# A change to a kernel

A Trainium2 kernel in raw Bass. Each change is traced through the code before it is run; then its result is given, and at the end why.

## The inputs

From the reference program:

~~~python
kernel_name = 'mk_sandwich_d1_jaxref_r8_e53ea6'
~~~

The reference program's inputs, by name, type and shape:

~~~text
L0_attn_x: float32 [8, 1024, 128]
L0_attn_Wq: float32 [1024, 128]
L0_attn_Wk: float32 [1024, 128]
L0_attn_Wv: float32 [2048, 128]
L0_attn_Wb: float32 [16, 128]
L0_attn_Wa: float32 [16, 128]
L0_attn_A_log: float32 [16]
L0_attn_dt_bias: float32 [16]
L0_attn_Wo: float32 [128, 2048]
L0_attn_conv_q: float32 [1024, 4]
L0_attn_conv_k: float32 [1024, 4]
L0_attn_conv_v: float32 [2048, 4]
L0_ffn_W_r: float32 [128, 128]
L0_ffn_W_k: float32 [128, 128]
L0_ffn_W_v: float32 [128, 128]
L0_ffn_mu_r: float32 [128]
L0_ffn_mu_k: float32 [128]
~~~

## The kernel

This version passes the check below. Parts that the changes do not touch are left out, as marked.

~~~python
import numpy as np
import concourse.bass as bass
from concourse import mybir
from contextlib import ExitStack
F32 = mybir.dt.float32
ALU = mybir.AluOpType
ACT = mybir.ActivationFunctionType
P = 128
NB = 8
T = 1024
D = 128
H = 16
# ... lines 13 to 16 left out
NC = T // C
# ... lines 18 to 21 left out
NT = T // P
# ... lines 23 to 27 left out
HALF = ((0, 64), (64, 128))
# ... lines 29 to 32 left out
K_ID, K_LE, K_GT, K_BD, K_ONE, K_MGT, K_MLE, K_XI = 0, 128, 256, 384, 512, 640, 704, 768
# ... lines 34 to 51 left out
        self.sem, self.per = sem, per
# ... lines 53 to 55 left out
def build(nc, x, wtab, wo, wab, hcol, cst, wf, mu, out):
    with ExitStack() as ctx:
        def sb(name, cols, dt=F32):
            return ctx.enter_context(nc.sbuf_tensor(name, [P, cols], dt))
        def sig(name, per=1):
            return Signal(ctx.enter_context(nc.semaphore(name)), per)
# ... lines 62 to 67 left out
        acc5 = accT[:].rearrange("p (j e q d) -> p j e q d", j=NT, e=2, q=4)
# ... lines 69 to 78 left out
        BD = {n: sb(n, NB * P) for n in ("KB", "QG", "PT", "NM", "Z", "X0", "X", "Y", "KT")}
        Vt = sb("Vt", NB * P)
        Rr = sb("Rr", NB * P)
# ... lines 82 to 100 left out
        def bd(n):
            return BD[n][:].rearrange("p (b c) -> p b c", b=NB)
        ps = ctx.enter_context(nc.psum_tensor("ps", [P, 8 * 512], F32))
        def bank(i, n=1):
            return ps[:, i * 512:(i + n) * 512]
        def kc(o, n=P):
            return k_all[:, o:o + n]
        ident = kc(K_ID)
        unit = lambda t, b: t[:, b * P:(b + 1) * P]
# ... lines 110 to 119 left out
        stats = sig("stats")
# ... lines 121 to 132 left out
        xt = [KBuf for KBuf in (BD["KB"], BD["QG"])]
        xn = [BD["PT"], BD["NM"]]
        wab_s = cv[:, 0:64]
        la = Vt
        be = Rr
        tmp = [U, S]
        x_tok = x.rearrange("b (j p) d -> b p j d", p=P)
        pairs = [(b // 2, b % 2) for b in range(NB)]
        with nc.Block() as block:
            @block.sync
            def _(sp):
# ... lines 144 to 148 left out
                for b in range(NB):
                    if b >= 2:
                        sp.wait_ge(x_free.sem, b - 1)
                    sp.dma_start(xt[b % 2][:].rearrange("p (j d) -> p j d", j=NT), x_tok[b]).then_inc(xt_in[b % 2].sem, 16)
            @block.gpsimd
            def _(pool):
# ... lines 155 to 160 left out
                for n in ("Z", "X0", "X", "Y", "KT"):
                    nc.gpsimd.memset(BD[n][:], 0.0).then_inc(bd_zero.sem, 1)
# ... lines 163 to 167 left out
                for n in ("KB", "QG", "PT", "NM"):
                    nc.gpsimd.memset(BD[n][:], 0.0).then_inc(bd_zero.sem, 1)
                pool.wait_ge(bd_zero.sem, len(BD))
            @block.vector
            def _(dve):
                chain = [0]
                def then(ins):
                    chain[0] += 1
                    ins.then_inc(dchain.sem, 1)
                    dve.wait_ge(dchain.sem, chain[0])
                for b in range(NB):
                    src = xt[b % 2][:].rearrange("p (j d) -> p j d", j=NT)
                    dst = xn[b % 2][:].rearrange("p (j d) -> p j d", j=NT)
                    dve.wait_ge(xt_in[b % 2].sem, 16 * (b // 2 + 1))
                    st = small[:, 0:6 * NT].rearrange("p (j k) -> p j k", j=NT)
                    ag = small[:, 64:64 + 2 * NT].rearrange("p (j k) -> p j k", j=NT)
                    for j in range(NT):
                        last = nc.vector.bn_stats(st[:, j, :], src[:, j, :])
                    then(last)
                    for j in range(NT):
                        last = nc.vector.bn_aggr(ag[:, j, :], st[:, j, :])
                    last.then_inc(stats.sem, 1)
                    dve.wait_ge(rstd_s.sem, b + 1)
                    then(nc.vector.reciprocal(small[:, 96:96 + NT], small[:, 88:88 + NT]))
                    if b >= 2:
                        dve.wait_ge(xn_tr.sem, b - 1)
                    for j in range(NT):
                        last = nc.vector.tensor_scalar(dst[:, j, :], src[:, j, :], ag[:, j, 0:1], small[:, 96 + j:97 + j],
                                                       ALU.subtract, ALU.mult)
                        if j == NT - 1:
# ... lines 198 to 201 left out
                raw = bank(0, 4).rearrange("p (n k) -> p n k", k=16)
                for hp in range(HP):
                    nc.vector.tensor_scalar(la[:, hp * P:(hp + 1) * P], raw[:, :, hp], hc[:, hp:hp + 1], None, ALU.add)
# ... lines 205 to 207 left out
                then(nc.vector.tensor_scalar(tmp[0][:], la[:], 0.0, None, ALU.max))
                dve.wait_ge(a_step.sem, 1)
                then(nc.vector.tensor_tensor(tmp[0][:], tmp[0][:], tmp[1][:], ALU.add))
                for hp in range(HP):
                    last = nc.vector.tensor_scalar(la[:, hp * P:(hp + 1) * P], tmp[0][:, hp * P:(hp + 1) * P],
                                                   hc[:, 8 + hp:9 + hp], -1.0, ALU.mult, ALU.mult)
                then(last)
                la4 = la[:].rearrange("p (h c b) -> p h c b", h=HP, c=NC)
                nc.vector.memset(la4[0:1, :, 0, :], RESET)
                then(nc.vector.memset(la4[64:65, :, 0, :], RESET))
                dve.sem_inc(v_step.sem, 1)
                then(nc.vector.tensor_scalar(be[:], be[:], 1.0, None, ALU.add))
                then(nc.vector.reciprocal(tmp[1][:], be[:]))
                then(nc.vector.tensor_scalar(be[:], tmp[1][:], 2.0, None, ALU.mult))
# ... lines 222 to 225 left out
                nc.vector.tensor_scalar(tp[:, :, 8:16], v8(be), -1.0, None, ALU.mult)
                dve.wait_ge(cexp.sem, 1)
                nc.vector.scalar_tensor_tensor(tr[:, :, 0:4], v8(tmp[0])[:, :, 0:4], -1.0, v8(be)[:, :, 0:4], ALU.mult, ALU.mult)
                dve.wait_ge(cexp.sem, 2)
                nc.vector.scalar_tensor_tensor(tr[:, :, 4:8], tr[:, :, 4:8], -1.0, v8(be)[:, :, 4:8], ALU.mult, ALU.mult)
                then(nc.vector.memset(S[:], 0.0))
            @block.scalar
            def _(act):
                act.wait_ge(zeroed.sem, 6)
                for b in range(NB):
                    act.wait_ge(stats.sem, b + 1)
                    ag = small[:, 64:64 + 2 * NT].rearrange("p (j k) -> p j k", j=NT)
                    nc.scalar.activation(small[:, 88:88 + NT], ag[:, :, 1], ACT.Sqrt, bias=eps[:, 0:1]).then_inc(rstd_s.sem, 1)
                    act.wait_ge(xn_tr.sem, b + 1)
                    nc.scalar.activation(xnT3[:, b, HALO:HALO + T], bank(4 + 2 * (b % 2), 2), ACT.Copy).then_inc(xn_ev.sem, 1)
# ... lines 241 to 243 left out
                def then(ins):
                    steps[0] += 1
                    ins.then_inc(rstd_v.sem, 1)
                    act.wait_ge(rstd_v.sem, steps[0])
                then(nc.scalar.activation(tmp[1][:], la[:], ACT.Abs))
                then(nc.scalar.activation(tmp[1][:], tmp[1][:], ACT.Exp, scale=-1.0))
                then(nc.scalar.activation(tmp[1][:], tmp[1][:], ACT.Ln, bias=1.0))
                then(nc.scalar.activation(hc[:, 8:16], hc[:, 8:16], ACT.Exp))
                nc.scalar.activation(be[:], be[:], ACT.Exp, scale=-1.0).then_inc(a_step.sem, 1)
                tp = tabP[:].rearrange("p (n k) -> p n k", k=24)
                tr = tabR[:].rearrange("p (n k) -> p n k", k=16)
                p8 = lambda i: bank(i, 2).rearrange("p (n k) -> p n k", k=8)
                act.wait_ge(cum.sem, 1)
                nc.scalar.activation(tmp[0][:], bank(0, 2), ACT.Exp).then_inc(cexp.sem, 1)
                p4 = lambda i: bank(i).rearrange("p (n k) -> p n k", k=4)
# ... lines 259 to 263 left out
            def _(pe):
                pe.wait_ge(c_in.sem, C_IN)
                for b in range(NB + 1):
                    if b < NB:
# ... lines 268 to 270 left out
                        for j in range(NT):
                            last = nc.tensor.transpose(unit(ps, 16 + 8 * (b % 2) + j), unit(xn[b % 2], j), ident)
                        last.then_inc(xn_tr.sem, 1)
                    if b:
                        pe.wait_ge(xn_ev.sem, b)
                        for c in range(NC):
                            for h in range(2):
                                o = (c * NB + b - 1) * 16
                                last = nc.tensor.matmul(ps[64 * h:64 * h + 64, o:o + 16],
# ... lines 280 to 285 left out
                for k in range(2):
                    nc.tensor.matmul(bank(k), kc(K_LE), la[:, k * 512:(k + 1) * 512], start=True, stop=True)
                    nc.tensor.matmul(bank(4 + k), kc(K_BD), la[:, k * 512:(k + 1) * 512], start=True, stop=True)
                nc.tensor.matmul(bank(2), kc(K_GT), la3[:, :, 0:4], start=True, stop=True)
                for a, z in HALF:
                    up = slice(64 - a, 128 - a)
                    nc.tensor.matmul(bank(3)[up], k_all[a:z, K_GT + a:K_GT + z], la3[a:z, :, 4:8], start=True, stop=True)
                    last = nc.tensor.matmul(bank(6)[up], k_all[a:z, K_LE + a:K_LE + z], la3[a:z, :, 4:8], start=True, stop=True)
# ... lines 294 to 378 left out
        pj = bank(0, 2).rearrange("p (b t) -> p b t", b=NB)
# ... lines 380 to 384 left out
        osq = BD["KB"]
        yt = (half(BD["X"], 1), half(BD["Y"], 1))
# ... lines 387 to 405 left out
        def pair(bk, o=0):
            return bank(bk, 2).rearrange("p (g n) -> p g n", g=2)[:, :, o:o + 4 * C]
        def tiny(bk):
            return bank(bk, 2).rearrange("p (g n) -> p g n", g=2)[:, :, 0:4]
# ... lines 410 to 424 left out
        def pe_dec(pe, n):
            pe.wait_ge(lm_ok.sem, lm_ok.at(n))
            pe.sem_inc(pe_go.sem, 1)
            for i, o in enumerate((K_LE, K_GT)):
                for cls in range(2):
                    for a, z in HALF:
                        c = (PB["dec"] + cls) * 512 + i * 4 * C
                        last = nc.tensor.matmul(ps[place(cls, a), c:c + 4 * C], k_all[a:z, o + a:o + z],
                                                Lm[a:z, i * 512 + cls * 4 * C:i * 512 + (cls + 1) * 4 * C], start=True, stop=True)
            last.then_inc(dec_mm.sem, 1)
        def pe_nk(pe, n):
            pe.wait_ge(sq_k.sem, sq_k.at(n))
            pe.sem_inc(pe_go.sem, 1)
            for i in range(4):
                for cls in range(2):
                    for a, z in HALF:
                        last = nc.tensor.matmul(ps[place(cls, a), (PB["nk"] + cls) * 512 + i:(PB["nk"] + cls) * 512 + i + 1],
# ... lines 442 to 444 left out
        def pe_nq(pe, n):
            pe.wait_ge(sq_q.sem, sq_q.at(n))
            pe.sem_inc(pe_go.sem, 1)
            for i in range(4):
                for h, (a, z) in enumerate(HALF):
                    last = nc.tensor.matmul(ps[:, (PB["nq"] + h) * 512 + i:(PB["nq"] + h) * 512 + i + 1],
                                            sq_qt[a:z, i * P:(i + 1) * P], k_all[a:z, K_BD + a:K_BD + a + 1], start=True, stop=True)
            last.then_inc(nq_mm.sem, 1)
        def pe_gram_k(pe, n):
            pe.wait_ge(silu_k.sem, silu_k.at(n))
            pe.sem_inc(pe_go.sem, 1)
            for i in range(4):
                for cls in range(2):
                    for a, z in HALF:
                        kb = blk64(sl, CLASSES[cls][i], a)
                        last = nc.tensor.matmul(ps[place(cls, a), col64(PB["gk"], cls, i)], kb, kb, start=True, stop=True)
            last.then_inc(gram_k.sem, 1)
        def pe_gram_p(pe, n):
# ... lines 463 to 465 left out
            for i in range(4):
                for cls in range(2):
                    for a, z in HALF:
                        last = nc.tensor.matmul(ps[place(cls, a), col64(PB["gp"], cls, i)], blk64(sl, CLASSES[cls][i], a),
                                                blk64(half(sl, 1), CLASSES[cls][i], a), start=True, stop=True)
            last.then_inc(gram_p.sem, 1)
        def pe_ktr(pe, n):
            pe.wait_ge(silu_k.sem, silu_k.at(n))
            pe.sem_inc(pe_go.sem, 1)
            for i in range(4):
                for cls in range(2):
                    for a, z in HALF:
                        last = nc.tensor.matmul(ps[place(cls, a), col64(PB["ktr"], cls, i)], blk64(sl, CLASSES[cls][i], a),
                                                k_all[a:z, K_ID + a:K_ID + z], start=True, stop=True)
            last.then_inc(k_tr.sem, 1)
        def pe_vtr(pe, m):
            pe.wait_ge(silu_v.sem, silu_v.at(m))
            for b in range(NB):
                last = nc.tensor.transpose(unit(ps, 4 * PB["vtr"] + b), sv[:, b * P:(b + 1) * P], ident)
            last.then_inc(v_tr.sem, 1)
        def pe_y(pe, m, l):
# ... lines 487 to 492 left out
            for i in range(4):
                for cls in range(2):
                    for a, z in HALF:
                        b = CLASSES[cls][i]
                        last = nc.tensor.matmul(ps[place(cls, a), col64(PB["y1" if l else "y0"], cls, i)], blk64(BD["NM"], b, a),
                                                blk64(BD["Z"], b, a), start=True, stop=True)
            last.then_inc(y_mm.sem, 1)
        def pe_x(pe, m):
            pe.wait_ge(z_ok.sem, z_ok.at(m, 1))
            pe.sem_inc(pe_go.sem, 1)
            for i in range(4):
                for cls in range(2):
                    for a, z in HALF:
                        last = nc.tensor.matmul(ps[place(cls, a), col64(PB["x"], cls, i)], blk64(BD["Z"], CLASSES[cls][i], a),
                                                k_all[a:z, K_ID + a:K_ID + z], start=True, stop=True)
            last.then_inc(x_mm.sem, 1)
        def pe_z(pe, m, l):
# ... lines 510 to 515 left out
            for i in range(4):
                for cls in range(2):
                    for a, z in HALF:
                        b = CLASSES[cls][i]
                        q = place(cls, a)
                        last = nc.tensor.matmul(ps[a:z, col64(PB["z1" if l else "z0"], cls, i)],
                                                BD["X" if l else "X0"][q, b * C:(b + 1) * C],
                                                BD["Y"][q, b * C:(b + 1) * C], start=True, stop=True)
            last.then_inc(z_mm.sem, 1)
        def pe_ks(pe, m):
# ... lines 526 to 530 left out
            for i in range(4):
                for cls in range(2):
                    for a, z in HALF:
                        b = CLASSES[cls][i]
                        last = nc.tensor.matmul(ps[place(cls, a), col128(PB["ks"], cls, i)], blk64(sl, b, a), unit(S, b)[a:z],
                                                start=True, stop=True)
            last.then_inc(ks_mm.sem, 1)
        def pe_u(pe, m, g):
# ... lines 539 to 541 left out
            for i in range(4):
                for a, z in HALF:
                    b = CLASSES[g][i]
                    last = nc.tensor.matmul(ps[a:z, col128(PB["u"], g, i)], blk64(BD["Z"], b, a), unit(Rr, b)[a:z],
                                            start=True, stop=True)
            last.then_inc(u_mms[g].sem, 1)
        def o_cols(h, b, d):
            return ps[d:d + 64, (PB["o"] + h) * 512 + b * C:(PB["o"] + h) * 512 + (b + 1) * C]
        def o_part(b, st, cls):
            for h, (a, z) in enumerate(HALF):
                for d in (0, 64):
                    if st:
                        last = nc.tensor.matmul(o_cols(h, b, d), S[a:z, b * P + d:b * P + d + 64], blk64(BD["QG"], b, a),
                                                start=(b == 0), stop=False)
                    else:
                        last = nc.tensor.matmul(o_cols(h ^ cls, b, d), U[a:z, b * P + d:b * P + d + 64], blk64(BD["PT"], b, a),
# ... lines 558 to 579 left out
        def pe_ds(pe, m):
# ... lines 581 to 584 left out
            for i in range(4):
                for cls in range(2):
                    for a, z in HALF:
                        b = CLASSES[cls][i]
                        last = nc.tensor.matmul(ps[place(cls, a), col128(PB["ds"], cls, i)], blk64(BD["KT"], b, a), unit(U, b)[a:z],
                                                start=True, stop=True)
            last.then_inc(ds_mm.sem, 1)
        def pe_ms(pe, m):
            pe.wait_ge(osq_ok.sem, osq_ok.at(m))
            pe.sem_inc(pe_go.sem, 1)
            for h in range(2):
                for i in range(4):
                    last = nc.tensor.matmul(ps[:, (PB["ms"] + h) * 512 + i:(PB["ms"] + h) * 512 + i + 1],
                                            osq[:, h * 512 + i * P:h * 512 + (i + 1) * P], kc(K_ONE, 1), start=True, stop=True)
            last.then_inc(ms_mm.sem, 1)
        def pe_wo(pe, m):
# ... lines 601 to 603 left out
            for h in range(2):
                for i in range(4):
                    last = nc.tensor.matmul(ps[:, col128(PB["wo"], h, i)], oo[:, h * 512 + i * P:h * 512 + (i + 1) * P],
                                            wo_s[:, h * D:(h + 1) * D], start=True, stop=True)
            last.then_inc(wo_mm.sem, 1)
        def act_tap0(act, n, j):
# ... lines 610 to 617 left out
            nc.scalar.activation(cv4[:, j], pj[:, :, 0:C], ACT.Copy, scale=tap(j, 0)).then_inc(tap0[j].sem, 1)
        def act_exp(act, n):
# ... lines 620 to 623 left out
            nc.scalar.activation(ex[:, 0:1024].rearrange("p (i g n) -> p g i n", i=2, g=2),
                                 bank(PB["dec"], 2).rearrange("p (g i n) -> p g i n", g=2, i=2), ACT.Exp).then_inc(dec_ex.sem, 1)
# ... lines 626 to 633 left out
        def act_sq_k(act, n):
# ... lines 635 to 637 left out
            nc.scalar.activation(sq_kt, half(sl, 0), ACT.Square).then_inc(sq_k.sem, 1)
# ... lines 639 to 650 left out
        def act_v(act, m):
# ... lines 652 to 656 left out
            for b in range(NB):
                last = nc.scalar.activation(unit(Vt, b), unit(ps, 4 * PB["vtr"] + b), ACT.Copy, scale=rv[:, b:b + 1])
            last.then_inc(v_ok.sem, 1)
        def act_x(act, m):
# ... lines 661 to 663 left out
            nc.scalar.activation(two(half(BD["X"], 0)), pair(PB["x"]), ACT.Copy).then_inc(x_ok.sem, 1)
        def act_y(act, m, l):
# ... lines 666 to 670 left out
            nc.scalar.activation(two(half(BD["Y"], 0)), pair(PB["y1" if l else "y0"]), ACT.Copy).then_inc(y_ok.sem, 1)
        def act_z1(act, m):
            act.wait_ge(z_mm.sem, z_mm.at(m))
            zp = pair(PB["z1"]).rearrange("p g (b c) -> p g b c", b=4)
            zs = two(half(BD["Z"], 0)).rearrange("p g (b c) -> p g b c", b=4)
# ... lines 676 to 678 left out
        def act_u(act, m, g):
# ... lines 680 to 683 left out
            nc.scalar.activation(half(U, g), bank(PB["u"] + g), ACT.Copy).then_inc(u_oks[g].sem, 1)
        def act_osq(act, m):
# ... lines 686 to 688 left out
            nc.scalar.activation(osq[:], bank(PB["o"], 2), ACT.Square).then_inc(osq_ok.sem, 1)
        def act_oc(act, m):
# ... lines 691 to 693 left out
            nc.scalar.activation(oo[:], bank(PB["o"], 2), ACT.Copy).then_inc(oc_ok.sem, 1)
        def act_yr(act, m):
# ... lines 696 to 699 left out
            for h in range(2):
                for i in range(4):
                    last = nc.scalar.activation(yt[h][:, i * D:(i + 1) * D], ps[:, col128(PB["wo"], h, i)], ACT.Copy,
                                                scale=ro[:, 4 * h + i:4 * h + i + 1])
# ... lines 704 to 709 left out
        def act_rv_exp(act, n):
            act.wait_ge(rv_ln.sem, rv_ln.at(n))
            nc.scalar.activation(rv, rv, ACT.Exp, scale=-0.5).then_inc(rv_ok.sem, 1)
# ... lines 713 to 715 left out
        def act_ro_exp(act, m):
            act.wait_ge(ro_ln.sem, ro_ln.at(m))
            nc.scalar.activation(ro, ro, ACT.Exp, scale=-0.5).then_inc(ro_ok.sem, 1)
# ... lines 719 to 724 left out
        def dve_conv(dve, n, j, lo=1, hi=TAPS):
            for k in range(lo, hi):
# ... lines 727 to 730 left out
                nc.vector.scalar_tensor_tensor(cv4[:, j], pj[:, :, k:k + C], tap(j, k), cv4[:, j],
                                               ALU.mult, ALU.add).then_inc(conv[j].sem, 1)
# ... lines 733 to 738 left out
        def dve_r2(dve, n):
# ... lines 740 to 743 left out
            nc.vector.reciprocal(r2, n2).then_inc(r2_ok.sem, 1)
        def dve_nqs(dve, n):
# ... lines 746 to 748 left out
            nc.vector.tensor_scalar(nqs.rearrange("p (g k) -> p g k", g=2), tiny(PB["nq"]), EPS_L2 * EPS_L2, EPS_RMS,
                                    ALU.max, ALU.mult).then_inc(nqs_ok.sem, 1)
        def dve_ro_in(dve, m):
# ... lines 752 to 755 left out
            nc.vector.tensor_tensor(ro.rearrange("p (g k) -> p g k", g=2), tiny(PB["ms"]),
                                    nqs.rearrange("p (g k) -> p g k", g=2), ALU.add).then_inc(ro_in.sem, 1)
        def dve_n(dve, n):
# ... lines 759 to 763 left out
            nc.vector.tensor_tensor(two(Nd[:]), pair(PB["gk"]), two(exN), ALU.mult).then_inc(nd_ok.sem, 1)
        def dve_p(dve, n):
# ... lines 766 to 769 left out
            nc.vector.tensor_tensor(two(half(BD["PT"], 0)), pair(PB["gp"]), two(exP), ALU.mult).then_inc(pt_ok.sem, 1)
        def dve_k(dve, n):
# ... lines 772 to 774 left out
            nc.vector.tensor_tensor(two(half(BD["KT"], 0)).rearrange("p g (b c) -> p g b c", b=4),
# ... lines 776 to 778 left out
                                    ALU.mult).then_inc(kt_ok.sem, 1)
# ... lines 780 to 784 left out
        def dve_sub(dve, n, lo, hi):
            for k in range(lo, hi):
                if k == 0:
# ... lines 788 to 790 left out
                    ins = nc.vector.tensor_tensor(prod, N16[:, 8:16, 0:8].rearrange("g a (o b) -> g a o b", o=1).to_broadcast([64, 8, 8, 8]),
                                                  X16[:, 0:8, 0:8].rearrange("g (o c) b -> g o c b", o=1).to_broadcast([64, 8, 8, 8]), ALU.mult)
                else:
                    dve.wait_ge(sub.sem, sub.at(n, k))
                if k == 1:
                    ins = nc.vector.tensor_reduce(WT.rearrange("g c a -> g a c"), prod, AX, ALU.add)
                elif k == 2:
                    ins = nc.vector.tensor_tensor(prod, X16[:, 8:16, 8:16].rearrange("g (o b) a -> g a o b", o=1).to_broadcast([64, 8, 8, 8]),
                                                  WT.rearrange("g (o c) b -> g o c b", o=1).to_broadcast([64, 8, 8, 8]), ALU.mult)
                elif k == 3:
                    ins = nc.vector.tensor_reduce(X16[:, 0:8, 8:16].rearrange("g c a -> g a c"), prod, AX, ALU.add)
                ins.then_inc(sub.sem, 1)
        def dve_z0(dve, m):
            dve.wait_ge(z_mm.sem, z_mm.at(m, 1))
            zp = pair(PB["z0"]).rearrange("p g (b c) -> p g b c", b=4)
            zs = two(half(BD["Z"], 0)).rearrange("p g (b c) -> p g b c", b=4)
# ... lines 807 to 810 left out
        def dve_r(dve, m, g):
# ... lines 812 to 816 left out
            for i in range(4):
                b = CLASSES[g][i]
                last = nc.vector.scalar_tensor_tensor(unit(Rr, b), ps[:, col128(PB["ks"], g, i)], cr[:, b:b + 1], unit(Vt, b),
                                                      ALU.mult, ALU.add)
            last.then_inc(r0r1[g].sem, 1)
        def dve_s(dve, m, g):
# ... lines 823 to 825 left out
            nc.vector.tensor_tensor(half(S, g), bank(PB["ds"] + g), half(Sg, g), ALU.add).then_inc(s_oks[g].sem, 1)
        def pool_lm(pool, n):
# ... lines 828 to 830 left out
            for i, o in enumerate((K_MGT, K_MLE)):
                last = nc.gpsimd.tensor_tensor(v3(Lm, i), over(kc(o, C), NB, C),
                                               tabP3[:, bass.ds(n, 1), 0:8].rearrange("p o b -> p b o").to_broadcast([P, NB, C]), ALU.mult)
            last.then_inc(lm_ok.sem, 1)
        def pool_bn(pool, n):
# ... lines 836 to 839 left out
            nc.gpsimd.tensor_tensor(row(bn), tabP3[:, bass.ds(n, 1), 8:16], row(r2), ALU.mult).then_inc(bn_ok.sem, 1)
        def pool_cr(pool, n):
# ... lines 842 to 846 left out
            nc.gpsimd.tensor_tensor(row(cr), tabR3[:, bass.ds(n, 1), 0:8], row(r2), ALU.mult).then_inc(cr_ok.sem, 1)
        def pool_sq_q(pool, n):
# ... lines 849 to 851 left out
            nc.gpsimd.tensor_tensor(sq_qt, half(sl, 1), half(sl, 1), ALU.mult).then_inc(sq_q.sem, 1)
        def pool_dmn(pool, n):
            pool.wait_ge(dec_ex.sem, dec_ex.at(n))
            pool.wait_ge(bn_ok.sem, bn_ok.at(n))
            nc.gpsimd.tensor_tensor(v3(ex, 0), v3(ex, 0), bcast(bn, C), ALU.mult).then_inc(dmn_ok.sem, 1)
        def pool_dmp(pool, n):
            pool.wait_ge(dec_ex.sem, dec_ex.at(n))
            nc.gpsimd.tensor_tensor(v3(ex, 1), v3(ex, 1), over(kc(K_MLE, C), NB, C), ALU.mult).then_inc(dmp_ok.sem, 1)
        def pool_sg(pool, m):
            for g in range(2):
# ... lines 862 to 865 left out
                nc.gpsimd.tensor_tensor(half(Sg, g).rearrange("p (b v) -> p b v", b=4), half(S, g).rearrange("p (b v) -> p b v", b=4),
                                        gam, ALU.mult).then_inc(sg_ok.sem, 1)
        def pool_acc(pool, m, h):
# ... lines 869 to 872 left out
            dst = acc3[:, bass.ds(m % NC, 1), :]
            nc.gpsimd.tensor_tensor(dst, dst, row(yt[h]), ALU.add).then_inc(acc_ok.sem, 1)
        def pool_nm(pool, n):
# ... lines 876 to 878 left out
            nc.gpsimd.tensor_tensor(v3(BD["NM"], 0), v3(Nd, 0), over(kc(K_MGT, C), NB, C), ALU.mult).then_inc(nm_ok.sem, 1)
        def pool_qg(pool, n):
# ... lines 881 to 884 left out
            nc.gpsimd.tensor_tensor(half(BD["QG"], 0), half(sl, 1), half(ex, 2), ALU.mult).then_inc(qg_ok.sem, 1)
# ... lines 886 to 891 left out
        def pool_elim(pool, n):
            pool.wait_ge(n_in.sem, n_in.at(n))
            pool.wait_ge(xi_ok.sem, xi_ok.at(n))
            for k in range(7):
# ... lines 896 to 901 left out
                else:
                    t = tmpE[0:64, 0:2 * r * c].rearrange("g (u j i) -> g u j i", u=2, j=c)
                    nc.gpsimd.tensor_tensor(t, NB8[:, :, c:8, k:c].rearrange("g u i o -> g u o i").to_broadcast([64, 2, c, r]),
                                            XB8[:, :, 0:c, k:c].to_broadcast([64, 2, c, r]), ALU.mult).then_inc(elim.sem, 1)
                    pool.wait_ge(elim.sem, elim.at(n, 2 * k))
                    nc.gpsimd.tensor_tensor(XB8[:, :, 0:c, c:8], XB8[:, :, 0:c, c:8], t, ALU.add).then_inc(elim.sem, 1)
# ... lines 908 to 924 left out
        def sp_g(sp, n):
# ... lines 926 to 928 left out
            for h, (a, z) in enumerate(HALF):
                sp.dma_start(half(ex, 2)[a:z], scrG[bass.ds(n, 1), h, :].to_broadcast([C, NB * C])).then_inc(g_in.sem, 16)
        def sp_gram(sp, n):
# ... lines 932 to 934 left out
            for h, (a, z) in enumerate(HALF):
# ... lines 936 to 952 left out
        def sp_z_in(sp, n):
# ... lines 954 to 957 left out
            for h, (a, z) in enumerate(HALF):
                sp.dma_start(v3(BD["Z"], 0)[a:z], rows(scrZ, h)).then_inc(z_in.sem, 16)
        def sp_x_in(sp, n):
# ... lines 961 to 963 left out
            for h, (a, z) in enumerate(HALF):
                sp.dma_start(v3(BD["X0"], 0)[a:z, 0:4], rows(scrX, h)[:, 0:4]).then_inc(x_in.sem, 16)
                sp.dma_start(v3(BD["X0"], 0)[other(a), 4:8], rows(scrX, h)[:, 4:8]).then_inc(x_in.sem, 16)
        def sp_start(sp):
            for h, n in enumerate(("X", "Y")):
                sp.wait_ge(g_cp.sem, g_cp.at(0, h + 1))
                sp.dma_start(scrG[:, h, :], half(BD[n], 1)).then_inc(g_out.sem, 16)
# ... lines 971 to 1151 left out
                dve_z0(dve, m)
            if n is not None:
                dve_conv(dve, n, 3)
        def pool_body(pool, l, m, n):
            if n is not None:
                pool_lm(pool, n)
            if m is not None:
                pool_qg(pool, m)
                pool_sq_q(pool, m)
            if n is not None:
                pool_bn(pool, n)
                pool_dmn(pool, n)
                pool_dmp(pool, n)
                pool_xi(pool, n)
                pool_cr(pool, n)
            if l is not None:
                pool_acc(pool, l, 0)
            if n is not None:
                pool_elim(pool, n)
                pool_nm(pool, n)
            if m is not None:
                pool_sg(pool, m)
            if l is not None:
                pool_acc(pool, l, 1)
        def program(eng, body):
            body(eng, None, None, 0)
            body(eng, None, 0, 1)
            body(eng, 0, 1, 2)
            with eng.Fori(1, STEPS - 3) as i:
                body(eng, i, i + 1, i + 2)
            body(eng, STEPS - 3, STEPS - 2, STEPS - 1)
            body(eng, STEPS - 2, STEPS - 1, None)
            body(eng, STEPS - 1, None, None)
        with nc.Block() as block:
            @block.sync
            def _(sp):
                sp_start(sp)
                program(sp, sp_body)
            @block.gpsimd
            def _(pool):
                pool.wait_ge(cexp.sem, 2)
                program(pool, pool_body)
            @block.scalar
            def _(act):
                act.preload_act_table_set("silu_and_others")
                act.wait_ge(g_tr.sem, g_tr.at(0))
                for h, n in enumerate(("X", "Y")):
                    nc.scalar.activation(v3(BD[n], 1), bank(4, 2).rearrange("p (b h t) -> p b h t", b=NB, h=2)[:, :, h, :],
                                         ACT.Copy).then_inc(g_cp.sem, 1)
                program(act, act_body)
            @block.vector
            def _(dve):
                program(dve, dve_body)
            @block.tensor
            def _(pe):
                for b in range(NB):
                    last = nc.tensor.transpose(unit(ps, 16 + b), tmp[0][:].rearrange("p (n b) -> p n b", b=NB)[:, :, b], ident)
                last.then_inc(g_tr.sem, 1)
                pe.wait_ge(g_cp.sem, g_cp.at(0))
                program(pe, pe_body)
        f_w = sig("f_w")
        f_zc = sig("f_zc")
        f_x = [sig("f_x0"), sig("f_x1")]
        f_out = [sig("f_out0"), sig("f_out1")]
        f_tr = sig("f_tr")
        f_st = [sig("f_st0"), sig("f_st1"), sig("f_st2")]
        f_sd = [sig("f_sd0"), sig("f_sd1"), sig("f_sd2")]
        f_nb = sig("f_nb")
        f_n0 = sig("f_n0")
        f_r1 = sig("f_r1")
        f_n1 = sig("f_n1")
        f_t1 = sig("f_t1")
        f_ev = sig("f_ev")
        f_wm = sig("f_wm")
        f_k = sig("f_k")
        f_rl = sig("f_rl")
        f_ka = sig("f_ka")
        f_r = sig("f_r")
        f_sg = sig("f_sg")
        f_v = sig("f_v")
# ... lines 1232 to 1240 stand in the diff
        wf_s = sq[:, 0:3 * P]
        wm = [sq[:, 384 + k * P:384 + (k + 1) * P] for k in range(4)]
        out_tok = out.rearrange("b (j p) d -> b p j d", p=P)
        t3 = lambda t: t[:].rearrange("p (j d) -> p j d", j=NT)
        st = [small[:, 48 * k:48 * k + 6 * NT].rearrange("p (j k) -> p j k", j=NT) for k in range(3)]
        ag = [small[:, 144 + 16 * k:160 + 16 * k].rearrange("p (j k) -> p j k", j=NT) for k in range(3)]
        sd = [small[:, 192 + 8 * k:200 + 8 * k] for k in range(3)]
        rs = [small[:, 216 + 8 * k:224 + 8 * k] for k in range(3)]
        nb = small[:, 240:248]
        mu1 = small[:, 248:250]
        with nc.Block() as block:
            @block.sync
            def _(sp):
# ... lines 1254 to 1263 stand in the diff
                    sp.wait_ge(f_out[k].sem, 16 * (NB // 2))
# ... lines 1265 to 1279 stand in the diff
                def then(ins):
                    chain[0] += 1
                    ins.then_inc(f_ch.sem, 1)
                    dve.wait_ge(f_ch.sem, chain[0])
                def stats(src, k):
                    for j in range(NT):
                        last = nc.vector.bn_stats(st[k][:, j, :], src[:, j, :])
                    then(last)
# ... lines 1288 to 1389 stand in the diff
                                                        start=(q == 0), stop=(q == 1))
                        last.then_inc(f_k.sem, 1)
                        for j in range(NT):
                            for q in range(2):
# ... lines 1394 to 1410 stand in the diff
    import concourse.bacc as bacc
    from concourse.bass_utils import run_bass_kernel_spmd
    f = lambda a: np.asarray(a)
    wk = f(L0_attn_Wk).reshape(HP, P, D)
    wq = f(L0_attn_Wq).reshape(HP, P, D)
    wv = f(L0_attn_Wv).reshape(HP, 2, P, D)
    w = np.stack([wk, wq, wv[:, 0], wv[:, 1]], 1)
    w = w.transpose(3, 0, 1, 2).reshape(D, HP, 2, 2 * P)
    ck = f(L0_attn_conv_k).reshape(HP, P, TAPS)
    cq = f(L0_attn_conv_q).reshape(HP, P, TAPS)
    cvw = f(L0_attn_conv_v).reshape(HP, 2, P, TAPS)
    taps = np.stack([ck, cq, cvw[:, 0], cvw[:, 1]], 1).transpose(2, 0, 1, 3).reshape(P, HP, 2, 2 * TAPS)
    wtab = np.concatenate([w, taps], 3)
    wo = f(L0_attn_Wo).reshape(D, HP, 2, DV).transpose(3, 1, 2, 0).reshape(DV, HP, 2 * D)
    wa = f(L0_attn_Wa).reshape(HP, 2, D).transpose(2, 1, 0)
    wb = f(L0_attn_Wb).reshape(HP, 2, D).transpose(2, 1, 0)
    wab = np.concatenate([np.concatenate([wa, wb], 2).reshape(D, 32), np.concatenate([wa, wb[:, ::-1]], 2).reshape(D, 32)], 1)
    col = lambda a: np.repeat(f(a).reshape(HP, 2).T, C, axis=0)
    hcol = np.concatenate([col(L0_attn_dt_bias), col(L0_attn_A_log)], 1)
    wf = np.concatenate([f(L0_ffn_W_r).T, f(L0_ffn_W_k).T, f(L0_ffn_W_v).T], 1)
    mu = np.stack([f(L0_ffn_mu_r), f(L0_ffn_mu_k)], 1)
    arrays = {"x": f(L0_attn_x), "wtab": wtab, "wo": wo, "wab": wab, "hcol": hcol, "cst": constants(), "wf": wf, "mu": mu}
    arrays = {k: np.ascontiguousarray(v) for k, v in arrays.items()}
    nc = bacc.Bacc("TRN2", target_bir_lowering=False, num_devices=1)
    args = [nc.dram_tensor(k, v.shape, mybir.dt.from_np(v.dtype), kind="ExternalInput").ap() for k, v in arrays.items()]
    out = nc.dram_tensor("out", (NB, T, D), F32, kind="ExternalOutput").ap()
    build(nc, *args, out)
    r = run_bass_kernel_spmd(nc, [arrays], core_ids=[0])
    return r.results[0]["out"]
~~~

## The check

Each version is built for the chip and then run in the instruction-level simulator with its race detector on. The run must end, and the outputs must be finite and agree with the reference within bounds. A version can fail by a data race, a semaphore race, a deadlock, NaN or inf, wrong values, a read of memory that it has not written, or a refusal by the build. The simulator fills memory that was never written with NaN and refuses most reads of bytes that still belong to an earlier tile.

## Change 1, to the kernel above

~~~diff
--- before.py
+++ after.py
@@ -1232,9 +1232,10 @@
         f_rg = sig("f_rg")
         f_n2 = sig("f_n2")
         f_y = sig("f_y")
+        f_r2 = sig("f_r2")
         f_ch = sig("f_ch")
         x_s = (BD["KB"], BD["QG"])
-        x1 = (BD["PT"], BD["NM"], BD["X0"])
+        x1 = (BD["PT"], BD["NM"], BD["X0"], Rr)
         yo = (BD["Z"], BD["X"])
         n1, ka, sg, rg = BD["Y"], U, S, oo
         hx = cv[:, 0:1 + T]
@@ -1254,10 +1255,12 @@
                 sp.dma_start(wf_s, wf).then_inc(f_w.sem, 16)
                 for b in range(2):
                     sp.dma_start(t3(x_s[b]), x_tok[b]).then_inc(f_x[b].sem, 16)
-                for b in range(NB):
-                    if b + 2 < NB:
-                        sp.wait_ge(f_r1.sem, b + 1)
-                        sp.dma_start(t3(x_s[b % 2]), x_tok[b + 2]).then_inc(f_x[b % 2].sem, 16)
+                for b in range(2, NB):
+                    sp.wait_ge(f_r1.sem, b - 1)
+                    sp.dma_start(t3(x_s[b % 2]), x_tok[b]).then_inc(f_x[b % 2].sem, 16)
+                    sp.wait_ge(f_y.sem, b - 1)
+                    sp.dma_start(out_tok[b - 2], t3(yo[b % 2])).then_inc(f_out[b % 2].sem, 16)
+                for b in range(NB - 2, NB):
                     sp.wait_ge(f_y.sem, b + 1)
                     sp.dma_start(out_tok[b], t3(yo[b % 2])).then_inc(f_out[b % 2].sem, 16)
                 for k in range(2):
@@ -1265,15 +1268,23 @@
             @block.gpsimd
             def _(pool):
                 nc.gpsimd.memset(hx[:, 0:1], 0.0).then_inc(f_zc.sem, 1)
-                for i in range(NB + 2):
-                    if i < NB:
-                        pool.wait_ge(f_n0.sem, i + 1)
-                        pool.wait_ge(f_x[i % 2].sem, 16 * (i // 2 + 1))
-                        nc.gpsimd.tensor_tensor(x1[i % 3][:], x1[i % 3][:], x_s[i % 2][:], ALU.add).then_inc(f_r1.sem, 1)
-                    if i >= 2:
-                        b = i - 2
+                for i in range(-2, NB + 1):
+                    if i + 2 < NB:
+                        b = i + 2
+                        pool.wait_ge(f_n0.sem, b + 1)
+                        pool.wait_ge(f_x[b % 2].sem, 16 * (b // 2 + 1))
+                        nc.gpsimd.tensor_tensor(x1[b % 4][:], x1[b % 4][:], x_s[b % 2][:], ALU.add).then_inc(f_r1.sem, 1)
+                    if i >= 1:
+                        b = i - 1
+                        pool.wait_ge(f_r2.sem, b + 1)
+                        if b >= 2:
+                            pool.wait_ge(f_out[b % 2].sem, 16 * (b // 2))
+                        for j in range(NT):
+                            last = nc.gpsimd.tensor_scalar(t3(yo[b % 2])[:, j, :], t3(rg)[:, j, :], ag[2][:, j, 0:1], rs[2][:, j:j + 1],
+                                                           ALU.subtract, ALU.mult)
+                        last.then_inc(f_n2.sem, 1)
                         pool.wait_ge(f_n2.sem, b + 1)
-                        nc.gpsimd.tensor_tensor(yo[b % 2][:], yo[b % 2][:], x1[b % 3][:], ALU.add).then_inc(f_y.sem, 1)
+                        nc.gpsimd.tensor_tensor(yo[b % 2][:], yo[b % 2][:], x1[b % 4][:], ALU.add).then_inc(f_y.sem, 1)
             @block.vector
             def _(dve):
                 chain = [0]
@@ -1288,102 +1299,108 @@
                     for j in range(NT):
                         last = nc.vector.bn_aggr(ag[k][:, j, :], st[k][:, j, :])
                     last.then_inc(f_st[k].sem, 1)
-                def norm(src, dst, k, done):
-                    for j in range(NT):
-                        last = nc.vector.tensor_scalar(dst[:, j, :], src[:, j, :], ag[k][:, j, 0:1], rs[k][:, j:j + 1],
-                                                       ALU.subtract, ALU.mult)
-                    last.then_inc(done.sem, 1)
                 dve.wait_ge(f_w.sem, 16)
                 then(nc.vector.tensor_scalar(mu1, muc[:], -1.0, 1.0, ALU.mult, ALU.add))
                 for k in range(2):
                     nc.vector.tensor_scalar(wm[2 * k], wf_s[:, k * P:(k + 1) * P], muc[:, k:k + 1], None, ALU.mult)
                     last = nc.vector.tensor_scalar(wm[2 * k + 1], wf_s[:, k * P:(k + 1) * P], mu1[:, k:k + 1], None, ALU.mult)
                 last.then_inc(f_wm.sem, 1)
-                for i in range(NB + 2):
-                    b = i - 1
-                    if i < NB:
-                        dve.wait_ge(f_tr.sem, i + 1)
+                for i in range(-2, NB + 1):
+                    if 0 <= i + 1 < NB:
+                        b = i + 1
+                        dve.wait_ge(f_r1.sem, b + 1)
+                        stats(t3(x1[b % 4]), 1)
+                    if i + 2 < NB:
+                        b = i + 2
+                        dve.wait_ge(f_tr.sem, b + 1)
                         stats(bank(0, 2).rearrange("p (j d) -> p j d", j=NT), 0)
-                        dve.wait_ge(f_sd[0].sem, i + 1)
+                        dve.wait_ge(f_sd[0].sem, b + 1)
                         then(nc.vector.reciprocal(rs[0], sd[0]))
                         nc.vector.scalar_tensor_tensor(nb, ag[0][:, :, 0], -1.0, rs[0], ALU.mult, ALU.mult).then_inc(f_nb.sem, 1)
-                    if i >= 2:
-                        dve.wait_ge(f_sd[2].sem, i - 1)
-                        then(nc.vector.reciprocal(rs[2], sd[2]))
-                        if i >= 4:
-                            dve.wait_ge(f_out[i % 2].sem, 16 * (i // 2 - 1))
-                        norm(t3(rg), t3(yo[i % 2]), 2, f_n2)
-                        dve.wait_ge(f_n2.sem, i - 1)
-                    if 0 < i <= NB:
-                        dve.wait_ge(f_v.sem, b + 1)
-                        dve.wait_ge(f_sg.sem, b + 1)
+                    if 0 <= i + 1 < NB:
+                        b = i + 1
+                        dve.wait_ge(f_sd[1].sem, b + 1)
+                        then(nc.vector.reciprocal(rs[1], sd[1]))
+                        if b:
+                            dve.wait_ge(f_t1.sem, b)
+                        for j in range(NT):
+                            last = nc.vector.tensor_scalar(t3(n1)[:, j, :], t3(x1[b % 4])[:, j, :], ag[1][:, j, 0:1], rs[1][:, j:j + 1],
+                                                           ALU.subtract, ALU.mult)
+                        last.then_inc(f_n1.sem, 1)
+                    if i >= 1:
+                        dve.wait_ge(f_sd[2].sem, i)
+                        nc.vector.reciprocal(rs[2], sd[2]).then_inc(f_r2.sem, 1)
+                    if 0 <= i < NB:
+                        dve.wait_ge(f_v.sem, i + 1)
+                        dve.wait_ge(f_sg.sem, i + 1)
+                        if i:
+                            dve.wait_ge(f_n2.sem, i)
                         nc.vector.tensor_tensor(rg[:], bank(4, 2), sg[:], ALU.mult).then_inc(f_rg.sem, 1)
-                        dve.wait_ge(f_rg.sem, b + 1)
+                        dve.wait_ge(f_rg.sem, i + 1)
                         stats(t3(rg), 2)
-                    if i < NB:
-                        dve.wait_ge(f_r1.sem, i + 1)
-                        stats(t3(x1[i % 3]), 1)
-                        dve.wait_ge(f_sd[1].sem, i + 1)
-                        then(nc.vector.reciprocal(rs[1], sd[1]))
-                        if i:
-                            dve.wait_ge(f_t1.sem, i)
-                        norm(t3(x1[i % 3]), t3(n1), 1, f_n1)
             @block.scalar
             def _(act):
                 def root(b, k):
                     act.wait_ge(f_st[k].sem, b + 1)
                     nc.scalar.activation(sd[k], ag[k][:, :, 1], ACT.Sqrt, bias=eps[:, 0:1]).then_inc(f_sd[k].sem, 1)
-                for i in range(NB + 1):
-                    b = i - 1
-                    if i < NB:
-                        root(i, 0)
-                    if i < NB:
-                        act.wait_ge(f_nb.sem, i + 1)
-                        if i >= 3:
-                            act.wait_ge(f_y.sem, i - 2)
-                        for j in range(NT):
-                            last = nc.scalar.activation(t3(x1[i % 3])[:, j, :], unit(ps, j), ACT.Identity,
-                                                        bias=nb[:, j:j + 1], scale=rs[0][:, j:j + 1])
-                        last.then_inc(f_n0.sem, 1)
-                    if i:
-                        act.wait_ge(f_k.sem, b + 1)
-                        if b:
-                            act.wait_ge(f_v.sem, b)
-                        nc.scalar.activation(ka[:], bank(4, 2), ACT.Relu).then_inc(f_rl.sem, 1)
-                        act.wait_ge(f_rl.sem, b + 1)
-                        nc.scalar.activation(ka[:], ka[:], ACT.Square).then_inc(f_ka.sem, 1)
-                        act.wait_ge(f_r.sem, b + 1)
-                        if b:
-                            act.wait_ge(f_rg.sem, b)
-                        nc.scalar.activation(sg[:], bank(6, 2), ACT.Sigmoid).then_inc(f_sg.sem, 1)
-                        root(b, 2)
-                    if i < NB:
-                        root(i, 1)
+                for i in range(-2, NB):
+                    if 0 <= i + 1 < NB:
+                        root(i + 1, 1)
+                    if i >= 0:
                         act.wait_ge(f_t1.sem, i + 1)
                         if i:
                             act.wait_ge(f_k.sem, i)
                             act.wait_ge(f_r.sem, i)
                         nc.scalar.activation(hx[:, 1:1 + T], bank(2, 2), ACT.Copy).then_inc(f_ev.sem, 1)
+                    if i + 2 < NB:
+                        b = i + 2
+                        root(b, 0)
+                        act.wait_ge(f_nb.sem, b + 1)
+                        if b >= 4:
+                            act.wait_ge(f_y.sem, b - 3)
+                        for j in range(NT):
+                            last = nc.scalar.activation(t3(x1[b % 4])[:, j, :], unit(ps, j), ACT.Identity,
+                                                        bias=nb[:, j:j + 1], scale=rs[0][:, j:j + 1])
+                        last.then_inc(f_n0.sem, 1)
+                    if i >= 0:
+                        act.wait_ge(f_k.sem, i + 1)
+                        if i:
+                            act.wait_ge(f_v.sem, i)
+                        nc.scalar.activation(ka[:], bank(4, 2), ACT.Relu).then_inc(f_rl.sem, 1)
+                        act.wait_ge(f_rl.sem, i + 1)
+                        nc.scalar.activation(ka[:], ka[:], ACT.Square).then_inc(f_ka.sem, 1)
+                        act.wait_ge(f_r.sem, i + 1)
+                        if i:
+                            act.wait_ge(f_rg.sem, i)
+                        nc.scalar.activation(sg[:], bank(6, 2), ACT.Sigmoid).then_inc(f_sg.sem, 1)
+                        root(i, 2)
             @block.tensor
             def _(pe):
                 pe.wait_ge(f_wm.sem, 1)
                 pe.wait_ge(f_zc.sem, 1)
-                for i in range(NB + 1):
-                    b = i - 1
-                    if i < NB:
+                for i in range(-2, NB):
+                    if i >= 0:
+                        pe.wait_ge(f_n1.sem, i + 1)
                         if i:
-                            pe.wait_ge(f_n0.sem, i)
-                        a, z = HALF[i % 2]
+                            pe.wait_ge(f_ev.sem, i)
+                        for j in range(NT):
+                            last = nc.tensor.transpose(unit(ps, 8 + j), unit(n1, j), ident)
+                        last.then_inc(f_t1.sem, 1)
+                    if i + 2 < NB:
+                        b = i + 2
+                        if b:
+                            pe.wait_ge(f_n0.sem, b)
+                        a, z = HALF[b % 2]
                         for g in range(2):
                             for e in range(2):
                                 last = nc.tensor.matmul(bank(g)[64 * e:64 * e + 64], k_all[a:z, K_ID + a:K_ID + z],
-                                                        acc5[a:z, 4 * g:4 * g + 4, e, i // 2, :], start=True, stop=True)
+                                                        acc5[a:z, 4 * g:4 * g + 4, e, b // 2, :], start=True, stop=True)
                         last.then_inc(f_tr.sem, 1)
-                    if i:
-                        pe.wait_ge(f_ev.sem, b + 1)
-                        if b:
-                            pe.wait_ge(f_rg.sem, b)
-                            pe.wait_ge(f_sg.sem, b)
+                    if i >= 0:
+                        pe.wait_ge(f_ev.sem, i + 1)
+                        if i:
+                            pe.wait_ge(f_rg.sem, i)
+                            pe.wait_ge(f_sg.sem, i)
                         for k in range(2):
                             for q in range(2):
                                 last = nc.tensor.matmul(bank(4 + k), wm[2 + q], hx[:, 1 - q + k * 512:1 - q + (k + 1) * 512],
@@ -1394,17 +1411,10 @@
                                 last = nc.tensor.matmul(unit(ps, 24 + j), hx[:, 1 - q + j * P:1 - q + (j + 1) * P], wm[q],
                                                         start=(q == 0), stop=(q == 1))
                         last.then_inc(f_r.sem, 1)
-                        pe.wait_ge(f_ka.sem, b + 1)
+                        pe.wait_ge(f_ka.sem, i + 1)
                         for j in range(NT):
                             last = nc.tensor.matmul(unit(ps, 16 + j), unit(ka, j), wf_s[:, 2 * P:3 * P], start=True, stop=True)
                         last.then_inc(f_v.sem, 1)
-                    if i < NB:
-                        pe.wait_ge(f_n1.sem, i + 1)
-                        if i:
-                            pe.wait_ge(f_ev.sem, i)
-                        for j in range(NT):
-                            last = nc.tensor.transpose(unit(ps, 8 + j), unit(n1, j), ident)
-                        last.then_inc(f_t1.sem, 1)
 def kernel(L0_attn_x, L0_attn_Wq, L0_attn_Wk, L0_attn_Wv, L0_attn_Wb, L0_attn_Wa, L0_attn_A_log, L0_attn_dt_bias,
            L0_attn_Wo, L0_attn_conv_q, L0_attn_conv_k, L0_attn_conv_v, L0_ffn_W_r, L0_ffn_W_k, L0_ffn_W_v,
            L0_ffn_mu_r, L0_ffn_mu_k):
~~~

### Trace

1. Hunks in order.
 - Names: `f_r2` is added, and `x1` grows to four buffers with `Rr`.
 - SP: the load/store loop becomes `range(2, NB)` plus a tail loop. It uses `f_r1`, `f_y`, `f_x`, `f_out`, `x_s` and `yo`.
 - Pool: the range becomes -2..8. The residual add runs for b=i+2. The third norm moves here from DVE and writes `yo`, incrementing `f_n2`.
 - DVE: `norm` is removed. Stats, reciprocals and the second norm are re-staged, and `f_r2` is produced.
 - ACT: range -2..7, with the hx copy moved ahead of the n0 evacuation; banks 0-1, 2-3, 4-7.
 - PE: range -2..7, with the n1 transposes moved first and the acc matmuls running two items ahead.

2. Names and buffers. `Rr` is `sb("Rr", NB * P)`, 1024 columns, the same size as the other `x1` members. Its first use here is for b=3: ACT writes all eight j slices, then `f_n0` is incremented. Pool adds in place only after `pool.wait_ge(f_n0.sem, b + 1)`. No read precedes the write. Reuse at b=4 is of `x1[0]`, after `act.wait_ge(f_y.sem, b - 3)`, which is `f_y` ≥ 1, the final add of item 0. Four buffers match that count.

3. Legality of the moved norm. On Pool, `tensor_scalar` reads `rg` (`oo`), `ag[2]` and `rs[2]`, and writes `yo`. `small` and `BD` are SBUF; `oo`'s allocation line is left out, but ACT's `oo[:]` copy and PE's use of slices of it as a matmul operand place it in SBUF. No PSUM operand reaches Pool.

4. Third-norm ordering. Does DVE overwrite `rg` or `ag[2]` while Pool reads them? DVE at i does `if i: dve.wait_ge(f_n2.sem, i)` before `rg` is rewritten. For i=1 that is `f_n2` ≥ 1, Pool's norm of item 0. `stats(t3(rg), 2)` follows that write, so `ag[2]` is covered as well. `rs[2]` is rewritten at i=2 for item 1, after the i=1 wait for `f_n2` ≥ 1. Pool reads after `pool.wait_ge(f_r2.sem, b + 1)`, and that reciprocal followed `f_sd[2]`, which followed `f_st[2]`. These accesses are ordered.

5. Now SP by hand. Before the loop, loads 0 and 1 are issued, bringing `f_x[0]` and `f_x[1]` to 16 each.
 - b=2: `sp.wait_ge(f_r1.sem, 1)`, load 2 into `x_s[0]`, taking `f_x[0]` to 32. Then `sp.wait_ge(f_y.sem, b - 1)`, value 1, then store 0.
 - b=3: `f_r1` ≥ 2, load 3 into `x_s[1]`, taking `f_x[1]` to 32. Then `f_y` ≥ 2, store 1.
 - b=7: `f_r1` ≥ 6, load 7, `f_y` ≥ 6, store 5.
 Load 3 is therefore placed behind the wait for `f_y` ≥ 1. The old loop at b=1 issued load 3 after `f_y` ≥ 1 as well, because b=0 there did load 2 and then waited for `f_y` ≥ 1.

6. Is the new Pool order compatible with that placement? Pool trips:
 - i=-2: add of item 0; needs `f_x[0]` ≥ 16. `f_r1`=1.
 - i=-1: add of item 1; needs `f_x[1]` ≥ 16. `f_r1`=2.
 - i=0: add of item 2; needs `f_x[0]` ≥ 32, from load 2, which SP issued after `f_r1` ≥ 1. `f_r1`=3. The second part is skipped, since `if i >= 1` is false.
 - i=1: first part, b=3: `pool.wait_ge(f_x[b % 2].sem, 16 * (b // 2 + 1))`, which is `f_x[1]` ≥ 32. Only load 3 supplies that.
 The second part of i=1 has b=0 and holds the first `.then_inc(f_y.sem, 1)`. It stands after the wait for load 3 in Pool's own program.

7. Could something else raise either semaphore? `f_x` is incremented only by the two initial loads and by `t3(x_s[b % 2])` in the SP loop. `f_y` is incremented only by Pool's final add. Both come from `sig`, and nothing outside this final section uses them in the printed lines; the whole SP and Pool bodies of the section are visible. The cycle is:
 - SP at b=2 waits for `f_y` ≥ 1 before reaching load 3.
 - Pool at i=1 waits for `f_x[1]` ≥ 32, which is load 3, before its first `f_y`.
 A wait on an engine's stream holds the instructions behind it; the Trainium skill describes each engine as having its own instruction stream and program counter, synchronized only through semaphores. Neither stream can pass.

8. Did the earlier order avoid it? The removed Pool loop at i=2 added item 2 and then finished item 0 (`b = i - 2`), raising `f_y` to 1 before i=3 asked for load 3. The new loop adds item 3 before finishing item 0, so the lookahead is three items while SP's loads run only two ahead of the stores. The old form was consistent and the new one is not.

9. Do the other engines reach that point cleanly?
 - PE i=-2,-1,0 writes items 0..2 into banks 0-1 by matmuls, items 1 and 2 after `f_n0` ≥ b.
 - DVE stats on banks 0-1 follow `f_tr`, and ACT follows `f_nb`.
 - At i=0, PE's n1 transposes wait for `f_n1` ≥ 1. DVE produces that at its i=-1, after `f_r1` ≥ 1 and `f_sd[1]` ≥ 1, the latter from ACT's `root(0, 1)` at i=-1. ACT issues that before the n0 pass of item 1, and DVE computes the item 0 stats first, so the orders agree.
 - Banks 2-3 are read by the hx copy after `f_t1` and rewritten after `f_ev`.
 - Banks 4-5 go from the k matmuls to Relu, through `f_ka` to the v matmuls, then to DVE after `f_v`. The next k matmuls wait for `f_rg`.
 - Banks 6-7 pass to Sigmoid after `f_r`, and the next r matmuls wait for `f_sg`.
 No conflict shows on the way.

10. DVE downstream of the stall: at i=2 it asks for `f_r1` ≥ 4 for item 3, which never arrives, so the other engines halt too. `f_out` waits for b ≥ 2 are never reached.

11. Weighing. The buffer rotation to four, the `rg`/`rs[2]` hand-off and the PSUM order hold in the steps above. The SP-Pool cycle of steps 5 to 7 depends on no timing and occurs on every schedule, with `f_y` at 0 and `f_x[1]` at 16. The forecast is that the run stops in the final section, with SP waiting to store item 0 and Pool waiting for the load of item 3.

Verdict before the run: it deadlocks (chance of passing: 2 in 100).

### Result

The version deadlocked.

~~~text
DeadlockException: Deadlock detected!
simulate(): machine quiescent with 31 timeline(s) still parked — deadlock:
  core 0 I-4581: parked on SemWait { wait: SyncWait { sync_type: semaphore, id: 237, ant_name: Some("f_y"), wait_mode: sem_ge_imm, wait_value: Some(1), wait_reg: None }, receive_overhead_ns: 0 }
  core 0 I-4622: parked on SemWait { wait: SyncWait { sync_type: semaphore, id: 212, ant_name: Some("f_x1"), wait_mode: sem_ge_imm, wait_value: Some(32), wait_reg: None }, receive_overhead_ns: 35 }
  core 0 I-4941: parked on SemWait { wait: SyncWait { sync_type: semaphore, id: 236, ant_name: Some("f_n2"), wait_mode: sem_ge_imm, wait_value: Some(1), wait_reg: None }, receive_overhead_ns: 7 }
[cut]
~~~

## Trying a fix

Steps 5 to 7 found this cycle: I-4581 is SP waiting for `f_y` 1, I-4622 is Pool waiting for `f_x1` 32, and I-4941 awaits `f_n2` 1; the message is then cut. Each load of item b must precede the wait for item b-3's store.

~~~diff
--- before.py
+++ after.py
@@ -1259,7 +1259,8 @@
                     sp.wait_ge(f_r1.sem, b - 1)
                     sp.dma_start(t3(x_s[b % 2]), x_tok[b]).then_inc(f_x[b % 2].sem, 16)
-                    sp.wait_ge(f_y.sem, b - 1)
-                    sp.dma_start(out_tok[b - 2], t3(yo[b % 2])).then_inc(f_out[b % 2].sem, 16)
-                for b in range(NB - 2, NB):
+                    if b >= 3:
+                        sp.wait_ge(f_y.sem, b - 2)
+                        sp.dma_start(out_tok[b - 3], t3(yo[(b - 3) % 2])).then_inc(f_out[(b - 3) % 2].sem, 16)
+                for b in range(NB - 3, NB):
                     sp.wait_ge(f_y.sem, b + 1)
                     sp.dma_start(out_tok[b], t3(yo[b % 2])).then_inc(f_out[b % 2].sem, 16)
~~~

Load 3 now needs only `f_r1` 2, and Pool's add of item b precedes its finish of item b-3 in the same order as SP. Eight stores remain, four per `f_out`, so the final wait of 64 is met. Store b-2 still precedes Pool's `f_out` wait for item b without a cycle. `x_s` stays guarded by `f_r1`. The remaining risk is a hidden fault in the re-staged loops or a left-out alias of `Rr`. Chance of passing: 88 in 100.

The patched version passed the check.

The run confirms that the cycle is gone in the simulator; the patched version was not run on a chip. The patch cures the fault, and the change's deeper lookahead stays whole. No store waits longer in order: Pool raises `f_y` to b - 2 only after `f_r1` has reached b + 1, past the b - 1 that load b asks for. The new tail, `range(NB - 3, NB)`, was not tested apart from the loop.

## Why change 1 failed

A wait holds back the later instructions of its own stream and, as the Trainium skill states, only semaphores tie one stream to another. So whatever Pool needs from SP before it raises `f_y` to a count must stand in SP's stream ahead of SP's wait for that count.

Before the change, Pool's order protected the same SP placement: at i=2 it finished item 0, before i=3 asked for load 3. The semaphore counts would be the same on a chip, so it would hang too (not run).

The trace in hindsight. The forecast was right, with the right cause; steps 5 to 7 decided it.

Step 10 is false in "at i=2 it asks for `f_r1` ≥ 4 for item 3, which never arrives, so the other engines halt too": DVE never reaches i=2. At i=1 it runs `if i: dve.wait_ge(f_n2.sem, i)`, value 1, and Pool's norm of item 0, the only source, stands behind the blocked `f_x[1]` wait. The third line of the message is that wait.

The patched version's pass supports steps 2 to 4 and 9 in the simulator. In step 3, `oo`'s allocation was left out and was inferred from its uses.

To carry over. When a software pipeline's lookahead is deepened on one engine, count on the DMA-issuing engine how many loads precede its first wait on the pipeline's output, and compare that with how many the consumer needs before its first increment of that output. Do the same for each later wait and the increment that meets it, since the first pair may agree and a later one may not.
